# A change to a kernel

A Trainium2 kernel in raw Bass. Each change is traced through the code before it is run; then its result is given, and at the end why.

## The inputs

From the reference program:

~~~python
kernel_name = 'mk_xattn_ffn_d2_seqx_r4_27e445'
~~~

The reference program's inputs, by name, type and shape:

~~~text
x: float32 [4, 512, 256]
ctx_1024: float32 [4, 1601, 256]
mask_Bx1xSxS2_ik1: int32 [4, 1, 512, 1601]
L0_xattn_Wq: float32 [256, 256]
L0_xattn_bq: float32 [256]
L0_xattn_Wk: float32 [256, 256]
L0_xattn_bk: float32 [256]
L0_xattn_Wv: float32 [256, 256]
L0_xattn_bv: float32 [256]
L0_ffn_w_q: float32 [256, 512]
L0_ffn_w_k: float32 [256, 512]
L0_ffn_w_gate: float32 [256, 64]
L0_ffn_value_experts: float32 [8, 8, 256, 64]
L0_ffn_output_experts: float32 [8, 8, 64, 256]
L1_xattn_wq_w: float32 [256, 256]
L1_xattn_wq_b: float32 [256]
L1_xattn_wk_w: float32 [256, 256]
L1_xattn_wk_b: float32 [256]
L1_xattn_wv_w: float32 [256, 256]
L1_xattn_wv_b: float32 [256]
L1_xattn_fo_w: float32 [256, 256]
L1_xattn_fo_b: float32 [256]
L1_ffn_gate_weight: float32 [32, 256]
L1_ffn_gate_up_proj: float32 [32, 384, 256]
L1_ffn_down_proj: float32 [32, 256, 192]
~~~

## The kernel

This version passes the check below. Parts that the changes do not touch are left out, as marked.

~~~python
from contextlib import ExitStack, contextmanager
import numpy as np
import concourse.bass as bass
from concourse import mybir
ALU = mybir.AluOpType
ACT = mybir.ActivationFunctionType
AX_X = mybir.AxisListType.X
F32 = mybir.dt.float32
BF16 = mybir.dt.bfloat16
I32 = mybir.dt.int32
P = 128
NB, S, D = 4, 512, 256
SK = 1601
NT = S // P
NC = D // P
NKT = -(-SK // P)
# ... lines 17 to 25 left out
HC, DC = 16, 16
SCALE_C = float(D) ** -0.5
NG, GH = 4, 4
NS = 3
VW = 32
TERMS = [(0, 0), (0, 1), (0, 2), (1, 0), (1, 1), (2, 0)]
KROWS = len(TERMS) * DC
MASKED = -1e20
# ... lines 34 to 40 stand in the diff
        self.nc, self.ctx = nc, ctx
        self.sems = []
    def sb(self, ctx, name, shape, dt=F32):
        return ctx.enter_context(self.nc.sbuf_tensor(name, shape, dt))
    def sem(self, name):
        s = self.ctx.enter_context(self.nc.semaphore(name))
        self.sems.append(s)
        return s
    @contextmanager
    def semaphores(self):
        self.sems = []
        with ExitStack() as self.ctx:
# ... lines 53 to 66 left out
def norm_vector(v, k, n, x, xn):
    for t in range(NT):
        v.bn_stats(k.stats[:, t, :], x[:, t, :]).then_inc(n.stats, 1)
    for t in range(NT):
        v.wait_ge(n.stats, t + 1)
        v.bn_aggr(k.mv[:, t, :], k.stats[:, t, :]).then_inc(n.aggr, 1)
    v.wait_ge(n.std, 1)
    v.reciprocal(k.rstd[:, :], k.std[:, :]).then_inc(n.rstd, 1)
    v.wait_ge(n.rstd, 1)
    for t in range(NT):
        v.tensor_scalar(xn[:, t, :], x[:, t, :], k.mv[:, t, 0:1], k.rstd[:, t:t + 1],
                        ALU.subtract, ALU.mult).then_inc(n.normed, 1)
def norm_scalar(act, k, n):
    act.wait_ge(n.aggr, NT)
    k.nc.scalar.activation(k.std[:, :], k.mv[:, :, 1], ACT.Sqrt, bias=k.eps[:, 0:1]).then_inc(n.std, 1)
def norm_tensor(pe, k, n, xn):
    for t in range(NT):
        pe.wait_ge(n.normed, t + 1)
        for c in range(NC):
            mm = pe.transpose(k.ps[:, c, t * P:(t + 1) * P], xn[:, t, c * P:(c + 1) * P], k.ident[:, :])
    mm.then_inc(n.turned, 1)
def turned_scalar(act, k, n, xT):
    act.wait_ge(n.turned, 1)
    k.nc.scalar.copy(xT[:, 0, :], k.ps[:, 0, :]).then_inc(n.xT_a, 1)
def turned_vector(v, k, n, xT):
    v.wait_ge(n.turned, 1)
    v.tensor_copy(xT[:, 1, :], k.ps[:, 1, :]).then_inc(n.xT_v, 1)
def turned_wait(eng, n):
    eng.wait_ge(n.xT_a, 1)
    eng.wait_ge(n.xT_v, 1)
def setup(k, A):
# ... lines 98 to 108 stand in the diff
            g.memset(k.sel[:, :, :], 0.0).then_inc(ones_done, 1)
            g.memset(k.onesb[:, :], 1.0).then_inc(ones_done, 1)
            g.memset(k.before[:, :], 0.0).then_inc(ones_done, 1)
            g.wait_ge(ones_done, 6)
            g.affine_select(out=k.before[:, :], in_=k.before[:, :], compare_op=ALU.is_ge, fill=1.0, base=0,
                            pattern=[[-1, P]], channel_multiplier=1).then_inc(sel_done, 1)
            for m in (k.ident, k.identb):
                g.affine_select(out=m[:, :], in_=m[:, :], compare_op=ALU.not_equal, fill=1.0, base=0,
                                pattern=[[-1, P]], channel_multiplier=1).then_inc(sel_done, 1)
            g.affine_select(out=k.causal[:, :], in_=k.causal[:, :], compare_op=ALU.is_ge, fill=MASKED, base=0,
                            pattern=[[-1, P]], channel_multiplier=1).then_inc(sel_done, 1)
            for part in range(3):
                g.wait_ge(sel_done, 4 + part)
# ... lines 122 to 129 stand in the diff
            v.memset(k.gp[:, :, :], 0.0).then_inc(eps_done, 1)
            for i in range(KD):
                v.memset(k.number[:, i:i + 1], float(i + 1)).then_inc(eps_done, 1)
# ... lines 133 to 150 stand in the diff
    n = NormSems(k, "na")
    (ld_x, ld_ctxT, ld_ctx, q_mm, q_ev, qk_mm, qk_ev, kb_mm, kb_ev, s_mm, top, top2, bias, exped, turned,
     pt_v, pt_a, pv_mm, o_ev, f_mm, f_ev, rsum, xb_done) = (
        k.sem("a_" + x) for x in (
            "ld_x", "ld_ctxT", "ld_ctx", "q_mm", "q_ev", "qk_mm", "qk_ev", "kb_mm", "kb_ev", "s_mm", "top", "top2",
            "bias", "exp", "turned", "pt_v", "pt_a", "pv_mm", "o_ev", "f_mm", "f_ev", "rsum", "xb"))
    with ExitStack() as own:
        ctxN = k.sb(own, "ctxN", [P, NKT, D])
        qT = k.sb(own, "a_qT", [P, NC, S])
        qk = k.sb(own, "a_qk", [P, NC, S])
# ... lines 161 to 168 left out
        block = own.enter_context(nc.Block())
        @block.sync
        def _(sp):
            sp.dma_start(k.x[:, :, :], A["x"][bass.ds(b, 1)].rearrange("a (t p) d -> p (a t) d", p=P)).then_inc(ld_x, 16)
            sp.dma_start(ctxT[:, :, :], A["ctxT"][bass.ds(b, 1)].rearrange("a (c p) s -> p (a c) s", p=P)).then_inc(ld_ctxT, 16)
            sp.dma_start(ctxN[:, 0:NKT - 1, :], A["ctx"][bass.ds(b, 1), 0:P * (NKT - 1)].rearrange(
                "a (t p) d -> p (a t) d", p=P)).then_inc(ld_ctx, 16)
            sp.dma_start(ctxN[0:KW[-1], NKT - 1, :], A["ctx"][bass.ds(b, 1), P * (NKT - 1):SK].rearrange(
                "a p d -> p (a d)")).then_inc(ld_ctx, 16)
            for c in range(NC):
                sp.dma_start(k.vxB[:, c], A["B_vx"][c * P:(c + 1) * P].rearrange("p h n -> p h n")).then_inc(k.ld_vx, 16)
            for a in range(2):
                for h in range(0, HB, 4):
                    sp.dma_start(k.oxB[a * DB:(a + 1) * DB, h:h + 4], A["B_ox"][h:h + 4, :, a].rearrange(
                        "h j p n -> p h j n")).then_inc(k.ld_ox, 16)
        @block.gpsimd
        def _(g):
# ... lines 186 to 191 stand in the diff
            turned_wait(pe, n)
            for m in range(NC):
                for c in range(NC):
                    mm = pe.matmul(ps[:, 2 + m, :], k.wqA[:, c, m * P:(m + 1) * P], k.xT[:, c, :],
                                   start=c == 0, stop=c == NC - 1)
                mm.then_inc(q_mm, 1)
            pe.wait_ge(q_ev, NC)
            for m in range(NC):
# ... lines 200 to 261 left out
        def _(act):
            norm_scalar(act, k, n)
            turned_scalar(act, k, n, k.xT)
            for m in range(NC):
                act.wait_ge(q_mm, m + 1)
                nc.scalar.activation(qT[:, m, :], ps[:, 2 + m, :], ACT.Identity,
                                     bias=k.bqA[:, m:m + 1]).then_inc(q_ev, 1)
            for i in range(NT + 1):
                if i < NT:
                    act.wait_ge(bias, i + 1)
                    if i >= 2:
                        act.wait_ge(turned, NKC * (i - 1))
                    nc.scalar.activation(prob[:, i % 2, :], ps[:, 0:4, :].rearrange("p a n -> p (a n)")[:, 0:SK],
                                         ACT.Exp, bias=mx[:, 2, i:i + 1], scale=SCALE_A,
# ... lines 276 to 287 left out
        def _(v):
            v.wait_ge(ld_x, 16)
            norm_vector(v, k, n, k.x, k.xn)
# ... lines 291 to 305 left out
            for i in range(NT + 2):
                if i < NT:
# ... lines 308 to 313 left out
                    v.tensor_scalar(mx[:, 2, i:i + 1], mx[:, 1, i:i + 1], kb[:, i:i + 1], -SCALE_A, ALU.subtract,
                                    ALU.mult).then_inc(bias, 1)
# ... lines 316 to 323 left out
def attention_b(k, A, b):
# ... lines 325 to 337 left out
    with ExitStack() as own:
        qz = k.sb(own, "b_qz", [P, HB, S])
        kT = k.sb(own, "b_kT", [P, HB // 2, S])
# ... lines 341 to 350 left out
        oT = k.sb(own, "b_oT", [P, S])
        gr = k.sb(own, "b_gr", [P, 2, NT, EB])
        gT = k.sb(own, "b_gT", [P, S], BF16)
        og = k.sb(own, "b_og", [P, 2, NJ, S])
        gp = k.gp
        block = own.enter_context(nc.Block())
        @block.gpsimd
        def _(g):
            g.memset(qz[:, :, :], 0.0).then_inc(zero_q, 1)
            for u in range(HB * NT):
                h, t = u // NT, u % NT
                g.wait_ge(val_sum, u + 1)
                g.tensor_copy(val[:, t, h, 1, :], val[:, t, h, 0, :]).then_inc(val_two, 1)
        @block.tensor
        def _(pe):
            norm_tensor(pe, k, n, k.xn)
# ... lines 367 to 427 left out
            def values(h):
                pe.wait_ge(ev_a, 2 * h + 2)
                pe.wait_ge(ev_v, 6 * h + 1)
                pe.wait_ge(val_two, NT * (h + 1))
                if h >= 1:
                    pe.wait_ge(o_ev, h)
                for i in range(NT):
                    mm = pe.matmul(ps[:, 5, i * P:S],
                                   val[:, i, h, :, :].rearrange("p a d -> p (a d)"),
                                   pT[:, OFF[i]:OFF[i] + S - i * P], start=i == 0, stop=i == NT - 1)
                mm.then_inc(pv_mm, 1)
# ... lines 439 to 450 left out
            for h in range(HB):
# ... lines 452 to 454 left out
                values(h)
# ... lines 456 to 460 left out
        def _(act):
# ... lines 462 to 471 left out
            def probabilities(h):
                for o, t in enumerate(ORDER):
# ... lines 474 to 477 left out
                    nc.scalar.activation(prob[:, h % 2, POFF[t]:POFF[t] + (t + 1) * P],
                                         ps[:, bank, off:off + (t + 1) * P], ACT.Exp, bias=mx[:, h, t:t + 1],
# ... lines 480 to 495 left out
        def _(v):
            norm_vector(v, k, n, k.x, k.xn)
# ... lines 498 to 532 left out
            def maxima(h):
                for o, t in enumerate(ORDER):
                    v.wait_ge(s_mm, NT * h + DONE[o])
                    bank, off = SC[t]
                    v.tensor_reduce(mx[:, h, t:t + 1], ps[:, bank, off:off + (t + 1) * P], AX_X, ALU.max,
                                    negate=True).then_inc(top, 1)
# ... lines 539 to 556 left out
            maxima(0)
            for h in range(HB):
# ... lines 559 to 561 left out
                if h + 1 < HB:
                    maxima(h + 1)
# ... lines 564 to 584 left out
def context_c(k, A, b):
    nc, ps = k.nc, k.ps
    ld_ctxT = [k.sem(f"x_ld_ctxT{i}") for i in range(2)]
    (k_mm, k_ev, v_mm, v_ev, split_k, stored) = (
        k.sem("x_" + x) for x in ("k_mm", "k_ev", "v_mm", "v_ev", "split_k", "stored"))
    with ExitStack() as own:
# ... lines 591 to 595 left out
        block = own.enter_context(nc.Block())
        @block.sync
        def _(sp):
            for r in range(2):
                sp.dma_start(ctxT[:, r], A["ctxT"][bass.ds(2 * b + r, 1)].rearrange("a (c p) s -> p (a c) s", p=P)).then_inc(ld_ctxT[r], 16)
            for r in range(2):
                for m in range(NC):
                    sp.wait_ge(split_k, 4 * (NC * r + m + 1))
                    sp.dma_start(k.k_parts[bass.ds(2 * b + r, 1), :, m * P:(m + 1) * P, :].rearrange("a i p s -> p (a i) s"),
                                 k3[:, r, :, m, :]).then_inc(stored, 16)
                sp.wait_ge(v_ev, NKT * (r + 1))
                sp.dma_start(k.v_all[bass.ds(2 * b + r, 1), :, 0:NKT - 1].rearrange("a p t d -> p (a t) d"),
                             vf[:, r, 0:NKT - 1]).then_inc(stored, 16)
                sp.dma_start(k.v_all[bass.ds(2 * b + r, 1), 0:KW[-1], NKT - 1].rearrange("a p d -> p (a d)"),
                             vf[0:KW[-1], r, NKT - 1]).then_inc(stored, 16)
            sp.wait_ge(stored, 16 * 2 * (NC + 2))
        @block.tensor
        def _(pe):
# ... lines 614 to 632 left out
        def _(act):
            for r in range(2):
                for m in range(NC):
                    if r:
                        act.wait_ge(split_k, 4 * (m + 1) - 2)
                    for i in range(NKC):
                        act.wait_ge(k_mm, NKC * (NC * r + m) + i + 1)
                        nc.scalar.activation(kf[:, m, i * BANK:i * BANK + KC[i]], ps[:, i, 0:KC[i]], ACT.Identity,
                                             bias=k.bkC[:, m:m + 1]).then_inc(k_ev, 1)
        @block.vector
        def _(v):
            at = 0
            for r in range(2):
                for m in range(NC):
                    v.wait_ge(k_ev, NKC * (NC * r + m + 1))
                    if at >= 8:
                        v.wait_ge(split_k, at - 4)
                    at = split3(v, split_k, at, kf[:, m, :], [k3[:, r, i, m, :] for i in range(3)], rest[:, m % 2, :])
                for i in range(NKT):
                    n = NKT * r + i
                    v.wait_ge(v_mm, n + 1)
                    v.tensor_tensor(vf[0:KW[i], r, i, :], ps[0:KW[i], 4 + n % 4, 0:D], k.bvC[0:KW[i], :], ALU.add).then_inc(v_ev, 1)
def attention_c(k, A, b):
# ... lines 656 to 659 left out
    (ld_v, v_ev, q_mm, q_ev, split_q, stored, biasN, biasT, tail) = (
        k.sem("c_" + x) for x in ("ld_v", "v_ev", "q_mm", "q_ev", "split_q", "stored", "biasN", "biasT", "tail"))
    ld_k = [k.sem(f"d_ld_k{i}") for i in range(NS)]
    ld_q = [k.sem(f"d_ld_q{i}") for i in range(NS)]
    (ld_m, mx_mm, mx_v, neg, split_m, m_turned, m_row, s_mm, exped, pv_mm, acc_ev, acc_turned, o_rec,
     o_nat, o_turned, oT_a, oT_v, f_mm, f_ev, xb_done, saved, ones) = (
        k.sem("d_" + x) for x in (
            "ld_m", "mx_mm", "mx_v", "neg", "split_m", "m_turned", "m_row", "s_mm", "exp", "pv_mm",
            "acc_ev", "acc_turned", "o_rec", "o_nat", "o_turned", "oT_a", "oT_v", "f_mm", "f_ev", "xb", "saved", "ones"))
    NU = NT * GH * NKC
    with ExitStack() as own:
        kS = k.sb(own, "kS", [P, NS, GH, SK + SK % 2], BF16)
        qS = k.sb(own, "qS", [P, NS, GH, S], BF16)
# ... lines 673 to 675 left out
        mrow = k.sb(own, "d_mrow", [3 * GH, S], BF16)
        prob = k.sb(own, "d_prob", [P, 2, GH, S])
        acc = k.sb(own, "d_acc", [P, S])
        rec = k.sb(own, "d_rec", [P, NT, GH])
        oN = k.sb(own, "d_oN", [P, NT, D])
        oT = k.sb(own, "d_oT", [P, NC, S])
        xb = k.sb(own, "d_xb", [P, NT, D])
        maskN = k.sb(own, "maskN", [P, NT, SK], BF16)
        maskT = k.sb(own, "maskT", [P, NKT, S], BF16)
        vaug = k.sb(own, "vaug", [P, NKT, HC, VW])
        q3 = k.sb(own, "c_q3", [P, 3, NC, S], BF16)
        rawN = k.sb(own, "c_rawN", [P, 2, SK], I32)
        rawT = k.sb(own, "c_rawT", [P, 2, 2, S], I32)
        qf, rest = oT, oN[:, :, :].rearrange("p t d -> p (t d)").rearrange("p (c s) -> p c s", c=NC)
        vf = prob[:, :, :, :].rearrange("p a h s -> p (a h s)")[:, 0:NKT * D].rearrange("p (t d) -> p t d", d=D)
        block = own.enter_context(nc.Block())
# ... lines 692 to 696 left out
        @block.sync
        def _(sp):
            def load_k(g):
                for r, (i, j) in enumerate(TERMS):
                    sp.dma_start(kS[r * DC:(r + 1) * DC, g % NS, :, 0:SK], k.k_parts[bass.ds(b, 1), i, g * GH * DC:(g + 1) * GH * DC].rearrange(
                        "a (h d) s -> d (a h) s", d=DC)).then_inc(ld_k[g % NS], 16)
            def load_maskN(t):
                sp.dma_start(rawN[:, t % 2, :], A["mask"][bass.ds(b, 1), t * P:(t + 1) * P].rearrange(
# ... lines 705 to 710 stand in the diff
            for t in range(2, NT):
                sp.wait_ge(biasN, t - 1)
                load_maskN(t)
            for j, (i, w) in enumerate(pairs):
                if j >= 2:
                    sp.wait_ge(biasT, j - 1)
# ... lines 717 to 723 stand in the diff
            for g in range(NG):
                sp.wait_ge(m_row, g + 1)
                for i in range(3):
                    sp.dma_start(qS[KROWS + i:KROWS + i + 1, g % NS, :, :],
                                 mrow[i * GH:(i + 1) * GH, :]).then_inc(ld_m, 16)
                if g >= 1 and g + NS - 1 < NG:
                    sp.wait_ge(s_mm, 2 * NKT * g)
                    load_k(g + NS - 1)
                    load_q(sp, g + NS - 1)
            sp.wait_ge(f_ev, NT)
            sp.dma_start(k.x_mid[bass.ds(b, 1)].rearrange("a (t p) d -> p (a t) d", p=P), k.x[:, :, :]).then_inc(saved, 16)
            sp.wait_ge(saved, 16)
        @block.gpsimd
        def _(g):
            for i in range(NS):
                g.memset(kS[KROWS:KROWS + 3, i, :, :].rearrange("p h s -> p (h s)").bitcast(F32), TWO_ONES).then_inc(ones, 1)
            g.wait_ge(ones, NS)
            g.tensor_tensor(xb[:, :, :], k.x[:, :, :], k.boC[:, :].unsqueeze(1).to_broadcast([P, NT, D]),
                            ALU.add).then_inc(xb_done, 1)
            g.memset(vaug[:, :, :, DC:DC + 1], 1.0).then_inc(tail, 1)
            g.memset(vaug[:, :, :, DC + 1:VW], 0.0).then_inc(tail, 1)
            for j, (i, w) in enumerate(pairs):
                g.wait_ge(ld_maskT[j % 2], 16 * (j // 2 + 1))
                g.tensor_scalar(maskT[0:KW[i], i:i + w, :], rawT[0:KW[i], j % 2, 0:w, :], 0.0, MASKED, ALU.is_equal,
                                ALU.mult).then_inc(biasT, 1)
        @block.tensor
        def _(pe):
            def maxima(g, u):
                t, h, i = u // (GH * NKC), u // NKC % GH, u % NKC
                n = NU * g + u
                if u == 0:
                    pe.wait_ge(ld_q[g % NS], 16 * len(TERMS) * (g // NS + 1))
                    pe.wait_ge(ld_k[g % NS], 16 * len(TERMS) * (g // NS + 1))
                if n >= 2:
                    pe.wait_ge(mx_v, n - 1)
                pe.matmul(ps[:, 5 + n % 2, 0:KC[i]], qS[0:KROWS, g % NS, h, t * P:(t + 1) * P],
                          kS[0:KROWS, g % NS, h, i * BANK:i * BANK + KC[i]], start=True, stop=True).then_inc(mx_mm, 1)
            def turn_maxima(g):
                pe.wait_ge(split_m, 4 * (g + 1))
                if g >= 2:
                    pe.wait_ge(o_nat, g - 1)
                for t in range(NT):
                    mm = pe.transpose(ps[0:3 * GH, 7, 0:BANK // 2].bitcast(BF16)[:, t * P:(t + 1) * P],
                                      m3[:, t, :, :].rearrange("p a h -> p (a h)"), k.identb[:, :])
                mm.then_inc(m_turned, 1)
# ... lines 769 to 785 left out
            def values(g, i, between):
                w = KW[i]
                pe.wait_ge(exped, 2 * (NKT * g + i) + 2)
                if g == 0 and i == 0:
                    pe.wait_ge(tail, 2)
                    pe.wait_ge(v_ev, 2)
                if g >= 1 and i == 0:
                    pe.wait_ge(acc_ev, g)
# ... lines 794 to 800 stand in the diff
                pe.wait_ge(acc_ev, g + 1)
                pe.wait_ge(m_row, min(g + 2, NG))
                if g >= 1:
                    pe.wait_ge(o_nat, g)
                for t in range(NT):
                    mm = pe.transpose(ps[:, 7, t * P:(t + 1) * P], acc[:, t * P:(t + 1) * P], k.ident[:, :])
                mm.then_inc(acc_turned, 1)
            norm_tensor(pe, k, n, k.xn)
# ... lines 809 to 814 left out
            for u in range(NU):
                maxima(0, u)
            turn_maxima(0)
            for g in range(NG):
                chunks = iter(range(NU if g + 1 < NG else 0))
                def maximum():
                    u = next(chunks, None)
                    if u is not None:
                        maxima(g + 1, u)
                for i in range(NKT):
                    scores(g, i, 0, maximum)
                    scores(g, i, 1, maximum)
                    if i == 1 and g >= 1:
# ... lines 828 to 839 stand in the diff
                    pe.wait_ge(exped, 2 * NKT * NG)
                    pe.wait_ge(o_nat, NG)
                for c in range(NC):
                    mm = pe.transpose(ps[:, c, t * P:(t + 1) * P], oN[:, t, c * P:(c + 1) * P], k.ident[:, :])
            mm.then_inc(o_turned, 1)
            pe.wait_ge(oT_a, 1)
            pe.wait_ge(oT_v, 1)
            for t in range(NT):
# ... lines 848 to 854 left out
        def _(act):
            norm_scalar(act, k, n)
            turned_scalar(act, k, n, k.xT)
            for m in range(NC):
                act.wait_ge(q_mm, m + 1)
                nc.scalar.activation(qf[:, m, :], ps[:, 2 + m, :], ACT.Identity,
                                     bias=k.bqC[:, m:m + 1]).then_inc(q_ev, 1)
            act.wait_ge(split_q, 4)
            act.dma_start(k.q_parts.rearrange("i (c p) s -> p i c s", p=P), q3[:, :, :, :]).then_inc(stored, 16)
            act.wait_ge(stored, 16)
# ... lines 865 to 870 left out
            for g in range(NG):
# ... lines 872 to 886 left out
        def _(v):
            def maxima(g):
# ... lines 889 to 915 left out
                v.wait_ge(o_rec, g + 1)
                v.tensor_tensor(oN[:, :, GH * DC * g:GH * DC * (g + 1)].rearrange("p t (h c) -> p t h c", h=GH),
                                o[:, :, :, 0:DC], rec[:, :, :].unsqueeze(3).to_broadcast([P, NT, GH, DC]),
                                ALU.mult).then_inc(o_nat, 1)
            norm_vector(v, k, n, k.x, k.xn)
            turned_vector(v, k, n, k.xT)
            def bias(t):
                v.wait_ge(ld_maskN[t % 2], 16 * (t // 2 + 1))
# ... lines 924 to 933 stand in the diff
            maxima(0)
            for g in range(NG):
                if g + 1 < NG:
                    maxima(g + 1)
            outputs(NG - 2)
            outputs(NG - 1)
            v.wait_ge(o_turned, 1)
            v.tensor_copy(oT[:, 1, :], ps[:, 1, :]).then_inc(oT_v, 1)
# ... lines 942 to 945 left out
def route(k, A, b):
    nc, ps = k.nc, k.ps
    n = NormSems(k, "nd")
    (l_mm, l_top, l_sub, exped, top8, out8, picked, den, rden, weight, step, counted, slotted, saved) = (
        k.sem("r_" + x) for x in (
            "l_mm", "l_top", "l_sub", "exp", "top8", "out8", "picked", "den", "rden", "weight", "step", "counted",
            "slotted", "saved"))
    with ExitStack() as own:
# ... lines 954 to 956 left out
        best = k.sb(own, "r_best", [P, NT, KD])
        rest = k.sb(own, "r_rest", [P, NT, ED])
        sel = k.sb(own, "r_sel", [P, NT, ED])
        selb = k.sb(own, "r_selb", [P, NT, ED], BF16)
        dn = k.sb(own, "r_dn", [P, 2, NT])
        w = k.sb(own, "r_w", [P, NT, ED])
        c0 = k.sb(own, "r_c0", [P, NT, ED])
        c1 = k.sb(own, "r_c1", [P, NT, ED])
        ok = k.sb(own, "r_ok", [P, NT, ED])
        pos = k.sb(own, "r_pos", [P, NT, ED])
# ... lines 967 to 978 stand in the diff
                    mm = pe.matmul(ps[:, 2, t * ED:(t + 1) * ED], k.xT[:, c, t * P:(t + 1) * P], k.wgD[:, c, :],
                                   start=c == 0, stop=c == NC - 1)
            mm.then_inc(l_mm, 1)
            pe.wait_ge(picked, 2)
            for t in range(NT + 1):
                for i in range(min(t, NT)):
                    mm = pe.matmul(ps[:, 3, t * ED:(t + 1) * ED], k.onesb[:, :], selb[:, i, :], start=i == 0,
                                   stop=t == NT and i == NT - 1)
                if t < NT:
                    mm = pe.matmul(ps[:, 3, t * ED:(t + 1) * ED], k.before[:, :], selb[:, t, :], start=t == 0, stop=True)
            mm.then_inc(counted, 1)
        @block.scalar
        def _(act):
            norm_scalar(act, k, n)
            turned_scalar(act, k, n, k.xT)
            act.wait_ge(l_sub, 1)
# ... lines 995 to 1001 stand in the diff
            lps = ps[:, 2, 0:NT * ED].rearrange("p (t e) -> p t e", e=ED)
            v.tensor_reduce(lmax[:, :], lps, AX_X, ALU.max).then_inc(l_top, 1)
            v.wait_ge(l_top, 1)
            v.tensor_tensor(logit[:, :, :], lps, lmax[:, :].unsqueeze(2).to_broadcast(wide), ALU.subtract).then_inc(l_sub, 1)
            v.wait_ge(exped, 1)
            for t in range(NT):
                v.max(best[:, t, :], e[:, t, :]).then_inc(top8, 1)
# ... lines 1009 to 1029 left out
            four = [P, NT, KD, ED]
# ... lines 1031 to 1037 left out
            v.tensor_scalar(ok[:, :, :], pos[:, :, :], float(CAP), None, ALU.is_lt).then_inc(step, 1)
            v.tensor_tensor(c0[:, :, :] if z is not c0 else c1[:, :, :], pos[:, :, :],
                            k.base[:, :].unsqueeze(1).to_broadcast(wide), ALU.add).then_inc(step, 1)
            y = c0 if z is not c0 else c1
            v.wait_ge(step, m + 6)
            v.tensor_tensor(pos[:, :, :], y[:, :, :], ok[:, :, :], ALU.mult).then_inc(step, 1)
            v.wait_ge(step, m + 7)
            v.tensor_scalar(y[:, :, :], pos[:, :, :], float(NSLOT), None, ALU.add).then_inc(step, 1)
            v.wait_ge(step, m + 8)
            v.tensor_tensor(prod[:, :, :, :], hot[:, :, :, :], y[:, :, :].unsqueeze(2).to_broadcast(four),
                            ALU.mult).then_inc(step, 1)
# ... lines 1049 to 1074 stand in the diff
    nc, ps = k.nc, k.ps
    ld = [k.sem(f"e_ld{i}") for i in range(3)]
    (turned, bT_ev, g_mm, u_mm, silu, h_done, d_mm, o_ev, zero_row, zero_stored) = (
        k.sem("e_" + x) for x in ("turned", "bT_ev", "g_mm", "u_mm", "silu", "h", "d_mm", "o_ev", "zero_row", "zero_stored"))
    stored = [k.sem(f"e_stored{i}") for i in range(2)]
    FH = FD // 2
    with ExitStack() as own:
        up = k.sb(own, "e_up", [P, 3, NC, 2 * FD])
        down = k.sb(own, "e_down", [FH, 3, 2, D])
        buf = k.sb(own, "e_buf", [P, 3, 2, D])
        bT = k.sb(own, "e_bT", [P, 2, NC, CAP])
        sg = k.sb(own, "e_sg", [FH, 2, 2, CAP])
        hT = k.sb(own, "e_hT", [FH, 2, 2, CAP])
# ... lines 1088 to 1102 stand in the diff
                pe.wait_ge(ld[e % 3], 48 * (e // 3 + 1))
                if e >= 2:
                    pe.wait_ge(bT_ev, e - 1)
                for c in range(NC):
                    for s in range(2):
                        mm = pe.transpose(ps[:, e % 2, c * CAP + s * P:c * CAP + (s + 1) * P],
                                          buf[:, e % 3, s, c * P:(c + 1) * P], k.ident[:, :])
                mm.then_inc(turned, 1)
# ... lines 1111 to 1120 left out
            for e in range(ED):
# ... lines 1122 to 1126 left out
                for part, done in ((0, g_mm), (1, u_mm)):
                    for j in range(2):
                        for c in range(NC):
                            mm = pe.matmul(ps[0:FH, 2 + 2 * part + e % 2, j * CAP:(j + 1) * CAP],
# ... lines 1131 to 1137 left out
        def _(act):
            act.wait_ge(zero_row, 1)
            act.dma_start(k.table_out[NSLOT:NSLOT + 1, :], zrow[:, :]).then_inc(zero_stored, 16)
            def store(e):
                act.wait_ge(o_ev, e + 1)
                act.dma_start(k.table_out[e * CAP:(e + 1) * CAP].rearrange("(s p) d -> p s d", p=P),
                              o[:, e % 2]).then_inc(stored[e % 2], 16)
# ... lines 1145 to 1158 left out
            for i in range(2):
                act.wait_ge(stored[i], 16 * (ED // 2))
            act.wait_ge(zero_stored, 16)
        @block.vector
        def _(v):
            v.memset(zrow[:, :], 0.0).then_inc(zero_row, 1)
            def read_out(e):
                v.wait_ge(d_mm, e + 1)
                if e >= 2:
                    v.wait_ge(stored[e % 2], 16 * (e // 2))
                v.tensor_copy(o[:, e % 2].rearrange("p s d -> p (s d)"), ps[:, 6 + e % 2, :]).then_inc(o_ev, 1)
            for e in range(ED):
                v.wait_ge(silu, e + 1)
                v.wait_ge(u_mm, e + 1)
                if e >= 2:
                    v.wait_ge(d_mm, e - 1)
                v.tensor_tensor(hT[:, e % 2].rearrange("p c s -> p (c s)"), sg[:, e % 2].rearrange("p c s -> p (c s)"),
                                ps[0:FH, 4 + e % 2, :], ALU.mult).then_inc(h_done, 1)
                if e >= 1:
                    read_out(e - 1)
            read_out(ED - 1)
def combine(k, out):
    nc = k.nc
    NTT = NB * NT
    ld_x = [k.sem(f"g_x{i}") for i in range(2)]
    stored = [k.sem(f"g_out{i}") for i in range(2)]
    ld_w, acc = k.sem("g_ld_w"), k.sem("g_acc")
    with ExitStack() as own:
        slot = k.sb(own, "g_slot", [P, NB, NT * KD], I32)
        wk = k.sb(own, "g_wk", [P, NB, NT * KD])
        rows = k.sb(own, "g_rows", [P, 2, KD, D])
        x = k.sb(own, "g_x", [P, 2, D])
        block = own.enter_context(nc.Block())
# ... lines 1192 to 1194 left out
        def _(sp):
            sp.dma_start(slot[:, :, :], k.slots.rearrange("b p j -> p b j")).then_inc(ld_w, 16)
            sp.dma_start(wk[:, :, :], k.choice_w.rearrange("b p j -> p b j")).then_inc(ld_w, 16)
            for t in range(NTT + 1):
                if t < NTT:
                    if t >= 2:
                        sp.wait_ge(stored[t % 2], 16 * (t // 2))
                    sp.dma_start(x[:, t % 2, :], xt[t]).then_inc(ld_x[t % 2], 16)
                if t >= 1:
                    sp.wait_ge(acc, KD * t)
                    sp.dma_start(ot[t - 1], x[:, (t - 1) % 2, :]).then_inc(stored[(t - 1) % 2], 16)
            for i in range(2):
                sp.wait_ge(stored[i], 16 * (NTT // 2))
        @block.gpsimd
        def _(g):
            g.wait_ge(ld_w, 32)
            for t in range(NTT):
                if t >= 2:
                    g.wait_ge(acc, KD * (t - 1))
                for i in range(KD):
                    j = (t % NT) * KD + i
                    g.indirect_dma_start(out=rows[:, t % 2, i, :], out_offset=None, in_=k.table_out[:, :],
                                         in_offset=bass.IndirectOffsetOnAxis(ap=slot[:, t // NT, j:j + 1], axis=0),
                                         bounds_check=NSLOT, oob_is_err=False).then_inc(k.gathered[t % 2], 16)
        @block.vector
        def _(v):
            v.wait_ge(ld_w, 32)
            for t in range(NTT):
                v.wait_ge(ld_x[t % 2], 16 * (t // 2 + 1))
                v.wait_ge(k.gathered[t % 2], 16 * KD * (t // 2 + 1))
                for i in range(KD):
                    j = (t % NT) * KD + i
                    if i:
                        v.wait_ge(acc, KD * t + i)
                    v.scalar_tensor_tensor(out=x[:, t % 2, :], in0=rows[:, t % 2, i, :], scalar=wk[:, t // NT, j:j + 1],
                                           in1=x[:, t % 2, :], op0=ALU.mult, op1=ALU.add).then_inc(acc, 1)
class Row(Build):
    def __init__(self, nc, ctx):
        super().__init__(nc, ctx)
        def sb(name, shape, dt=F32):
            return self.sb(ctx, name, shape, dt)
        def dram(name, shape, dt):
            return nc.dram_tensor(name, shape, dt, kind="Internal").ap()
        self.ps = ctx.enter_context(nc.psum_tensor("ps", [P, 8, BANK], F32))
# ... lines 1239 to 1249 left out
        self.xn = sb("xn", [P, NT, D])
        self.xT = sb("xT", [P, NC, S])
# ... lines 1252 to 1258 left out
        self.q_parts = dram("q_parts", [3, D, S], BF16)
        self.k_parts = dram("k_parts", [NB, 3, D, SK], BF16)
        self.v_all = dram("v_all", [NB, P, NKT, D], F32)
        self.x_mid = dram("x_mid", [NB, S, D], F32)
        self.table_in = dram("table_in", [NSLOT, D], F32)
        self.table_out = dram("table_out", [NSLOT + 1, D], F32)
        self.slots = dram("slots", [NB, P, NT * KD], I32)
        self.choice_w = dram("choice_w", [NB, P, NT * KD], F32)
        self.onesb = sb("onesb", [P, P], BF16)
        self.before = sb("before", [P, P], BF16)
        self.number = sb("number", [P, KD])
# ... lines 1270 to 1276 stand in the diff
        for dst, src in ((self.wqA, "A_wq"), (self.wkTA, "A_wkT"), (self.wvA, "A_wv"), (self.wqB, "B_wq"),
                         (self.wkB, "B_wk"), (self.wgB, "B_wg"), (self.wqC, "C_wq"), (self.wkC, "C_wk"),
                         (self.wvC, "C_wv"), (self.woC, "C_wo"), (self.wgD, "D_wg")):
            yield dst[:, :, :], A[src].rearrange("(c p) n -> p c n", p=P)
        for dst, src in ((self.bqA, "A_bq"), (self.bkA, "A_bk"), (self.bqC, "C_bq"), (self.bkC, "C_bk")):
            yield dst[:, :], A[src]
        for dst, src in ((self.bvA, "A_bv"), (self.bvC, "C_bv"), (self.boC, "C_bo")):
            yield dst[:, :], A[src].partition_broadcast(P)
def program(nc, A, out):
    with ExitStack() as whole:
# ... lines 1287 to 1289 left out
        with nc.Fori(0, NB // 2) as b:
            with k.semaphores():
                context_c(k, A, b)
        with nc.Fori(0, NB) as b:
            with k.semaphores(), ExitStack() as second:
# ... lines 1295 to 1304 left out
def layouts(i):
# ... lines 1306 to 1308 left out
    ctx, mask = _np.asarray(i["ctx_1024"]), _np.asarray(i["mask_Bx1xSxS2_ik1"])[:, 0]
    T = lambda x: _np.asarray(x).T
    cols = lambda x: _np.asarray(x).reshape(-1, 128).T
    a = {
        "x": i["x"], "ctx": ctx, "ctxT": ctx.transpose(0, 2, 1), "mask": mask, "maskT": mask.transpose(0, 2, 1),
# ... lines 1314 to 1326 left out
def kernel(**inputs):
# ... lines 1328 to 1334 left out
    out = nc.dram_tensor("out_0", (NB, S, D), F32, kind="ExternalOutput").ap()
# ... lines 1336 to 1338 left out
~~~

## The check

Each version is built for the chip and then run in the instruction-level simulator with its race detector on. The run must end, and the outputs must be finite and agree with the reference within bounds. A version can fail by a data race, a semaphore race, a deadlock, NaN or inf, wrong values, a read of memory that it has not written, or a refusal by the build. The simulator fills memory that was never written with NaN and refuses most reads of bytes that still belong to an earlier tile.

## Change 1, to the kernel above

~~~diff
--- before.py
+++ after.py
@@ -34,7 +34,7 @@
 ED, KD = 32, 8
 CAP, FD = 256, 192
 NSLOT = ED * CAP
-ZFILL = 8
+ZFILL = NSLOT // S
 TWO_ONES = float(np.array(0x3F803F80, np.uint32).view(np.float32))
 class Build:
     def __init__(self, nc, ctx):
@@ -98,11 +98,12 @@
     nc = k.nc
     ones_done, sel_done, loaded, eps_done = (k.sem(x) for x in ("set_zero", "set_sel", "set_weights", "set_eps"))
     zeros_done = k.sem("set_zeros")
-    with ExitStack() as own:
-        zeros = k.sb(own, "zeros", [P, NSLOT * D // P // ZFILL])
-        block = own.enter_context(nc.Block())
+    with nc.Block(no_gpsimd_drain=True) as block:
         @block.gpsimd
         def _(g):
+            g.wait_ge(zeros_done, 2)
+            for i in range(ZFILL):
+                g.dma_start(k.table_in.rearrange("(i p t) d -> i p t d", i=ZFILL, p=P)[i], k.xr[:, :, :]).then_inc(k.scattered, 16)
             g.memset(k.ident[:, :], 0.0).then_inc(ones_done, 1)
             g.memset(k.identb[:, :], 0.0).then_inc(ones_done, 1)
             g.memset(k.causal[:, :], 0.0).then_inc(ones_done, 1)
@@ -122,8 +123,11 @@
                 v = k.sel[:, :, :].rearrange("p j (a i) -> p j a i", a=2)
                 g.affine_select(out=v, in_=v, compare_op=ALU.not_equal, fill=1.0, base=-EB * part,
                                 pattern=[[-2, NJ], [-1, 2], [0, DB]], channel_multiplier=1).then_inc(sel_done, 1)
+            g.wait_ge(sel_done, 7)
         @block.vector
         def _(v):
+            v.memset(k.xr[:, :, :], 0.0).then_inc(zeros_done, 1)
+            v.memset(k.slot[:, :], NSLOT).then_inc(zeros_done, 1)
             v.memset(k.eps[:, :], EPS).then_inc(eps_done, 1)
             for e in range(EB):
                 v.memset(k.desc[:, e:e + 1], float(EB - e)).then_inc(eps_done, 1)
@@ -133,18 +137,21 @@
             for e in range(ED):
                 v.memset(k.base[:, e:e + 1], float(CAP * e - NSLOT)).then_inc(eps_done, 1)
             v.memset(k.carry[:, :], 0.0).then_inc(eps_done, 1)
-            v.memset(zeros[:, :], 0.0).then_inc(zeros_done, 1)
         @block.sync
         def _(sp):
-            sp.wait_ge(zeros_done, 1)
-            for i in range(ZFILL):
-                sp.dma_start(k.table_in.rearrange("(i p r) d -> i p (r d)", i=ZFILL, p=P)[i], zeros[:, :]).then_inc(k.zeroed, 16)
-            sp.wait_ge(k.zeroed, 16 * ZFILL)
             n = 0
             for dst, src in k.weights(A):
                 sp.dma_start(dst, src).then_inc(loaded, 16)
                 n += 1
             sp.wait_ge(loaded, 16 * n)
+def scatter_rows(g, k, b):
+    g.wait_ge(k.scattered, 16 * ZFILL + b * (16 * NT * KD))
+    for t in range(NT):
+        for i in range(KD):
+            j = t * KD + i
+            g.indirect_dma_start(out=k.table_in[:, :], out_offset=bass.IndirectOffsetOnAxis(
+                ap=k.slot[:, j:j + 1], axis=0), in_=k.xr[:, t, :], in_offset=None,
+                bounds_check=NSLOT - 1, oob_is_err=False).then_inc(k.scattered, 16)
 def attention_a(k, A, b):
     k.ld_vx, k.ld_ox = k.sem("ld_vx"), k.sem("ld_ox")
     nc, ps = k.nc, k.ps
@@ -186,6 +193,7 @@
             g.wait_ge(ld_x, 16)
             g.tensor_tensor(xb[:, :, :], k.x[:, :, :], k.bvA[:, :].unsqueeze(1).to_broadcast([P, NT, D]),
                             ALU.add).then_inc(xb_done, 1)
+            scatter_rows(g, k, b)
         @block.tensor
         def _(pe):
             norm_tensor(pe, k, n, k.xn)
@@ -705,6 +713,7 @@
                     "a p s -> p (a s)")).then_inc(ld_maskN[t % 2], 16)
             load_maskN(0)
             load_k(0)
+            sp.wait_ge(stored, 16)
             load_maskN(1)
             sp.dma_start(vf[:, 0:NKT - 1, :], k.v_all[bass.ds(b, 1), :, 0:NKT - 1, :].rearrange("a p t d -> p (a t) d")).then_inc(ld_v, 16)
             sp.dma_start(vf[0:KW[-1], NKT - 1, :], k.v_all[bass.ds(b, 1), 0:KW[-1], NKT - 1, :].rearrange("a p d -> p (a d)")).then_inc(ld_v, 16)
@@ -717,7 +726,6 @@
                 rows = KW[i + w - 1]
                 sp.dma_start(rawT[0:rows, j % 2, 0:w, :], A["maskT"][bass.ds(b, 1), i * P:i * P + (w - 1) * P + rows].rearrange(
                     "a (w p) s -> p (a w) s", w=w)).then_inc(ld_maskT[j % 2], 16)
-            sp.wait_ge(stored, 16)
             for g in range(1, NS):
                 load_k(g)
                 load_q(sp, g)
@@ -794,7 +802,7 @@
                 for h in range(GH):
                     mm = pe.matmul(ps[VW * h:VW * (h + 1), 4, :], vaug[0:w, i, GH * g + h, :],
                                    prob[0:w, i % 2, h, :], start=i == 0, stop=i == NKT - 1)
-                    if h == 1:
+                    if h % 2:
                         between()
                 mm.then_inc(pv_mm, 1)
             def turn_out(g):
@@ -828,12 +836,9 @@
                         turn_out(g - 1)
                     if i >= 1:
                         values(g, i - 1, maximum)
-                if g + 1 < NG:
-                    for u in chunks:
-                        maxima(g + 1, u)
-                values(g, NKT - 1, lambda: None)
-                if g + 1 < NG:
-                    turn_maxima(g + 1)
+                    if i == NKT - 1 and g + 1 < NG:
+                        turn_maxima(g + 1)
+                values(g, NKT - 1, maximum)
             turn_out(NG - 1)
             for t in range(NT):
                 if t == 0:
@@ -924,10 +929,9 @@
                 v.tensor_scalar(maskN[:, t, :], rawN[:, t % 2, :], 0.0, MASKED, ALU.is_equal,
                                 ALU.mult).then_inc(biasN, 1)
             bias(0)
-            bias(1)
             v.wait_ge(q_ev, NC)
             split3(v, split_q, 0, qf[:, :, :], [q3[:, i, :, :] for i in range(3)], rest)
-            for t in range(2, NT):
+            for t in range(1, NT):
                 bias(t)
             v.wait_ge(biasN, NT)
             v.wait_ge(split_q, 4)
@@ -967,12 +971,11 @@
         hot = k.sb(own, "r_hot", [P, NT, KD, ED])
         prod = k.sb(own, "r_prod", [P, NT, KD, ED])
         slotf = k.sb(own, "r_slotf", [P, NT * KD])
-        slot = k.sb(own, "r_slot", [P, NT * KD], I32)
         wk = k.sb(own, "r_wk", [P, NT * KD])
         block = own.enter_context(nc.Block())
         @block.tensor
         def _(pe):
-            norm_tensor(pe, k, n, k.xn)
+            norm_tensor(pe, k, n, k.xr)
             turned_wait(pe, n)
             for t in range(NT):
                 for c in range(NC):
@@ -995,7 +998,8 @@
             nc.scalar.activation(e[:, :, :], logit[:, :, :], ACT.Exp).then_inc(exped, 1)
         @block.vector
         def _(v):
-            norm_vector(v, k, n, k.x, k.xn)
+            v.wait_ge(k.scattered, 16 * ZFILL + (b + 1) * (16 * NT * KD))
+            norm_vector(v, k, n, k.x, k.xr)
             turned_vector(v, k, n, k.xT)
             wide = [P, NT, ED]
             v.wait_ge(l_mm, 1)
@@ -1049,26 +1053,15 @@
             v.wait_ge(step, m + 9)
             v.tensor_reduce(slotf[:, :], prod[:, :, :, :].rearrange("p t k e -> p (t k) e"), AX_X, ALU.add).then_inc(step, 1)
             v.wait_ge(step, m + 10)
-            v.tensor_copy(slot[:, :], slotf[:, :]).then_inc(slotted, 1)
+            v.tensor_copy(k.slot[:, :], slotf[:, :]).then_inc(slotted, 1)
             v.tensor_tensor(prod[:, :, :, :], hot[:, :, :, :], w[:, :, :].unsqueeze(2).to_broadcast(four),
                             ALU.mult).then_inc(step, 1)
             v.wait_ge(step, m + 11)
             v.tensor_reduce(wk[:, :], prod[:, :, :, :].rearrange("p t k e -> p (t k) e"), AX_X, ALU.add).then_inc(slotted, 1)
-        @block.gpsimd
-        def _(g):
-            g.wait_ge(slotted, 1)
-            g.wait_ge(k.zeroed, 16 * ZFILL)
-            for t in range(NT):
-                for i in range(KD):
-                    j = t * KD + i
-                    g.indirect_dma_start(out=k.table_in[:, :], out_offset=bass.IndirectOffsetOnAxis(
-                        ap=slot[:, j:j + 1], axis=0), in_=k.xn[:, t, :], in_offset=None,
-                        bounds_check=NSLOT - 1, oob_is_err=False).then_inc(k.scattered, 16)
-            g.wait_ge(k.scattered, (b + 1) * (16 * NT * KD))
         @block.sync
         def _(sp):
             sp.wait_ge(slotted, 2)
-            sp.dma_start(k.slots[bass.ds(b, 1)].rearrange("a p j -> p (a j)"), slot[:, :]).then_inc(saved, 16)
+            sp.dma_start(k.slots[bass.ds(b, 1)].rearrange("a p j -> p (a j)"), k.slot[:, :]).then_inc(saved, 16)
             sp.dma_start(k.choice_w[bass.ds(b, 1)].rearrange("a p j -> p (a j)"), wk[:, :]).then_inc(saved, 16)
             sp.wait_ge(saved, 32)
 def experts(k, A):
@@ -1088,15 +1081,20 @@
         o = k.sb(own, "e_o", [P, 2, 2, D])
         zrow = k.sb(own, "e_zrow", [1, D])
         block = own.enter_context(nc.Block())
+        @block.gpsimd
+        def _(g):
+            scatter_rows(g, k, NB)
         @block.sync
         def _(sp):
             for e in range(ED):
                 if e >= 3:
                     sp.wait_ge(d_mm, e - 2)
                 i = e % 3
-                sp.dma_start(buf[:, i], k.table_in[e * CAP:(e + 1) * CAP].rearrange("(s p) d -> p s d", p=P)).then_inc(ld[i], 16)
                 sp.dma_start(up[:, i], A["D_up"][e].rearrange("(c p) f -> p c f", p=P)).then_inc(ld[i], 16)
                 sp.dma_start(down[:, i], A["D_down"][e].rearrange("(j f) d -> f j d", f=FH)).then_inc(ld[i], 16)
+                if e == 0:
+                    sp.wait_ge(k.scattered, 16 * ZFILL + 16 * NT * KD * (NB + 1))
+                sp.dma_start(buf[:, i], k.table_in[e * CAP:(e + 1) * CAP].rearrange("(s p) d -> p s d", p=P)).then_inc(ld[i], 16)
         @block.tensor
         def _(pe):
             def turn(e):
@@ -1270,7 +1268,8 @@
         self.base = sb("base", [P, ED])
         self.carry = sb("carry", [P, ED])
         self.wgD = sb("wgD", [P, NC, ED])
-        self.zeroed = ctx.enter_context(nc.semaphore("zeroed"))
+        self.xr = sb("xr", [P, NT, D])
+        self.slot = sb("slot", [P, NT * KD], I32)
         self.scattered = ctx.enter_context(nc.semaphore("scattered"))
         self.gathered = [ctx.enter_context(nc.semaphore(f"gathered{i}")) for i in range(2)]
     def weights(self, A):
~~~

### Trace

1. Hunks in order.
- Constants: `ZFILL = NSLOT // S` = 8192 // 512 = 16.
- Setup: the `zeros` buffer goes, 16 fills of `table_in` move to the GpSimd queue, sourced from `k.xr` and counted on `k.scattered`. The block takes `no_gpsimd_drain=True`, and a wait on `sel_done` 7 is added.
- `scatter_rows` is new. It is called in attention_a and in experts, and the scatter in route is removed.
- attention_c, SP: `stored` wait moves before `load_maskN(1)`.
- attention_c, PE: `h == 1` becomes `h % 2`, the leftover maxima loop goes, and `turn_maxima(g + 1)` moves before the last `values`.
- attention_c, Vector: `bias(1)` moves after `split3`.
- route: xn becomes `k.xr`, slot becomes `k.slot`, and Vector waits on `k.scattered`.
- experts: `buf` loads come last, behind a wait at e = 0.
- Row: `xr` and `slot` are added, `zeroed` is dropped.

2. Fill shapes. `"(i p t) d -> i p t d"` with i=16, p=128 gives t=4, so each fill is [128, 4, 256], matching `xr` [P, NT, D] in F32. Dtypes agree, and GpSimd may issue plain DMAs. The source is written by `v.memset(k.xr...)` and the index by `v.memset(k.slot[:, :], NSLOT)`, each incrementing `zeros_done`. `g.wait_ge(zeros_done, 2)` needs both, so nothing is read unwritten.

3. Does leaving the setup block without the GpSimd drain expose unfinished memory? The six memsets are waited for by `ones_done` 6. The `sel_done` increments are `before` 1, two identities 2, `causal` 1, and three parts on `sel`, 7 in total. `g.wait_ge(sel_done, 7)` covers all of them. The fills stay in flight, but the semaphore that counts them is allocated on Row's `ctx`, outside the cleared groups. Whether the builder knows the keyword is not visible.

4. `scattered` by hand. The fills bring 16*16 = 256. Scatter b=0 waits 256 and adds 16*4*8 = 512, reaching 768. Route 0's Vector waits 256 + 1*512 = 768. Scatter b=1 waits 768 and reaches 1280; route 1 waits 1280. Scatter b=3 waits 1792 and reaches 2304; route 3 waits 2304. Experts call `scatter_rows(g, k, NB)`: wait 2304, reach 2816. SP waits 256 + 512*5 = 2816. Every wait equals the full sum of what has been issued, so no partial completion of other DMAs can satisfy it, which is the danger the Trainium skill's DMA page describes for shared semaphores.

5. What does the first scatter write? All of `slot` is 8192, with `bounds_check=NSLOT - 1` = 8191 and `oob_is_err=False`, so all rows are dropped. Does a dropped row still count? The old route gave overflowing tokens NSLOT too: `pos` times `ok`, then plus NSLOT, is 8192 when `ok` is 0. One whole DMA out of bounds is a stronger case, but the increment belongs to the DMA rather than the row. Scatter b=1 then writes route 0's rows, and the experts call writes route 3's, so each batch is scattered once.

6. Can `xr` or `slot` be overwritten while a scatter reads them? The first instruction on Vector in route is `v.wait_ge(k.scattered, ...)`, ahead of `norm_vector`, whose `tensor_scalar` writes `xr`, and of `v.tensor_copy(k.slot[:, :], ...)` on the same queue. PE reads `xr` after `n.normed`. The store of `k.slots` waits `slotted` 2 and then `saved` 32, all before the block ends. The next scatter starts a later block. attention_a to attention_c still use `k.xn`, a separate buffer, so the norms there do not touch the scatter source.

7. Wait operand: `16 * ZFILL + b * (...)` uses a loop variable on GpSimd and Vector. The old code used `(b + 1) * (...)` on GpSimd, and every engine runs the loop. An integer on the left of the sum is the only new form.

8. attention_c, SP against Vector. SP: `load_maskN(0)`, `load_k(0)`, wait `stored` 16. `stored` comes from ACT after `split_q` 4, which Vector makes after `bias(0)` and `q_ev`. `bias(0)` needs only `load_maskN(0)`, issued before the wait. Had `bias(1)` stayed before `split3` there would be a cycle, and it was moved. Later, `load_maskN(2)` needs `biasN` 1 and `load_maskN(3)` needs `biasN` 2, both given by Vector after `split3` without needing later loads. `load_q(sp, g)` for g = 1, 2 still follows the `stored` wait on SP.

9. PE chunk count. NU = 4*4*4 = 64 (1601 columns, banks of 512, NKC = 4). With the leftover loop gone, all 64 maxima of group g+1 must be issued before `turn_maxima(g + 1)`, because it waits `split_m` 4*(g+2), which Vector gives after all its maxima. At i = 12 the values calls made are i-1 = 0..11, twelve, two betweens each: 24. Scores contribute 26 calls times the betweens per call, whose body is left out. With one each, 50 chunks are issued and PE blocks for ever; with two each, 52 + 24 = 76, enough.

10. Which count is likelier cannot be settled from printed lines. Two heads per half would suit two betweens: the old order then gives 52 + 12 = 64 exactly, and the new one finishes at i = 10 (4 + 10*6 = 64), two trips ahead of `turn_maxima`. That fits the moved call, but it is an inference.

11. The second between, at h = 3, runs before `mm.then_inc(pv_mm, 1)`. `maxima` binds no `mm` of this scope, so the increment stays on the value matmul. Maxima use banks 5 and 6, values bank 4.

12. Bank 7 with the earlier `turn_maxima(g + 1)`: for g+1 >= 2 it waits `o_nat` g, so outputs(g-1) has finished reading bank 7. `turn_out(g)` comes later and waits `m_row` min(g+2, 4). For g = 1, `turn_out(0)` at i = 1 precedes it, and Vector can reach outputs(0). Chunks before `turn_out` in a group are unchanged, since values first runs after it. `values(g, 12)` waits `exped`, which depends on scores already issued.

13. `m_row` may now come earlier, so SP may write `qS` rows of slot (g+1) % 3 earlier. For group 3, slot 0, SP has already passed `s_mm` 26 at g = 1, so group 0's readers are done.

14. experts: three DMAs per e on `ld[e % 3]`, 48 each, only reordered. The wait at e = 0 precedes the first `table_in` read, and `up` and `down` do not depend on it.

15. Space: the printed attention_c tensors sum to about 162 KB per partition, and the persistent ones are partly hidden. Growth is 4096 + 128 bytes, so the total cannot be formed. Some risk stays.

16. Weighing: the riskiest new access is the in-flight scatter reading `xr` and `slot`, closed by `v.wait_ge(k.scattered, 16 * ZFILL + (b + 1) * (16 * NT * KD))`. No printed line shows a fault. The chief open danger is a PE hang at `turn_maxima` if scores call between only once; space comes second. The forecast is a pass.

Verdict before the run: it passes the check (chance of passing: 73 in 100).

### Result

The version passed the check.

## Why change 1 passed

A near version failed with a semaphore race:

~~~text
SemaphoreRace: SP (I-193) clears semaphore 104:set_sel from 7 to 0 but is not ordered after these increments of it, which may then land after it:
  Pool (I-97) (incremented it to 7)
~~~

From that version to this one:

~~~diff
--- before.py
+++ after.py
@@ -124,4 +124,5 @@
                 g.affine_select(out=v, in_=v, compare_op=ALU.not_equal, fill=1.0, base=-EB * part,
                                 pattern=[[-2, NJ], [-1, 2], [0, DB]], channel_multiplier=1).then_inc(sel_done, 1)
+            g.wait_ge(sel_done, 7)
         @block.vector
         def _(v):
@@ -929,8 +930,7 @@
                                 ALU.mult).then_inc(biasN, 1)
             bias(0)
-            bias(1)
             v.wait_ge(q_ev, NC)
             split3(v, split_q, 0, qf[:, :, :], [q3[:, i, :, :] for i in range(3)], rest)
-            for t in range(2, NT):
+            for t in range(1, NT):
                 bias(t)
             v.wait_ge(biasN, NT)
~~~

The setup block now ends without the GpSimd drain (`no_gpsimd_drain=True`), so nothing at its end waits for the last Pool instructions. The fragile place is the last `affine_select` on `k.sel`: it raises `sel_done` from 6 to 7, and inside the loop the highest wait is `4 + part` = 6. The before-version of setup printed no wait on 7 either; there the block was a plain `nc.Block()`, whose drain likely protected it.

The near version shows the gap: SP clears `set_sel` "from 7 to 0 but is not ordered after these increments of it", naming Pool (I-97), "incremented it to 7". The added `g.wait_ge(sel_done, 7)` makes Pool itself wait for that completion before leaving the block, so the clear is ordered after it. The deciding rule, that a clear must be ordered after every earlier increment of the semaphore, comes from the message. The GPSIMD page agrees in part: an instruction's completion gates only what waits on its semaphore.

The cross-block scatter holds because `k.scattered` is allocated on Row's `ctx`, and each wait equals the whole sum issued: 256, 768, 1280, 1792, 2304, 2816.

The two versions also differ in the place of `bias(1)`. SP issues `load_maskN(1)` only after `stored`, which follows `split3`, so `bias(1)` before `split3` would close a cycle: likely, not run separately.

On a chip. No chip run of this version is shown, and a pass in the simulator leaves that open.

The trace in hindsight. The forecast was right. Step 3 decided it: it counted 1 + 2 + 1 + 3 = 7 increments and closed on `g.wait_ge(sel_done, 7)`, though it asked about unfinished memory rather than the semaphore's clear. Step 8 found the `bias(1)` cycle. One detail of step 8 is false: `biasN` 1 is given by `bias(0)`, which stands before `split3`, and of the two only `biasN` 2 comes after it; the conclusion of the step stands. Steps 9 and 10 rested on the left-out body of `scores`, and the open-space remark in step 15 on hidden buffers; the pass settles both, as well as the keyword in step 3 and the register expression in step 7. Step 16 ranked the scatter as riskiest and passed over the semaphore clear that the near version broke.

To carry over. When a block drops its end-of-block GpSimd drain, check that the last increment of each semaphore on that queue is covered by a wait or an explicit drain before the semaphore is cleared, not only the increments that later instructions needed.
